# A change to a kernel

A Trainium2 kernel in raw Bass. Each change is traced through the code before it is run; then its result is given, and at the end why.

## The inputs

From the reference program:

~~~python
kernel_name = 'mk_xattn_ffn_d1_seqx_r8_71bc03'
~~~

The reference program's inputs, by name, type and shape:

~~~text
x: float32 [16, 128, 128]
ctx_1024: float32 [16, 128, 128]
L0_xattn_Wq: float32 [8, 64]
L0_xattn_bq: float32 [64]
L0_xattn_Wk: float32 [8, 64]
L0_xattn_bk: float32 [64]
L0_xattn_Wv: float32 [8, 64]
L0_xattn_bv: float32 [64]
L0_xattn_Wo: float32 [1024, 128]
L0_xattn_bo: float32 [128]
L0_ffn_router_w: float32 [128, 8]
L0_ffn_wv: float32 [8, 128, 512]
L0_ffn_sv: float32 [8, 1, 512]
L0_ffn_w: float32 [8, 128, 512]
L0_ffn_s: float32 [8, 1, 512]
L0_ffn_w1: float32 [8, 512, 128]
L0_ffn_s1: float32 [8, 1, 128]
~~~

## The kernel

This version passes the check below. Parts that the changes do not touch are left out, as marked.

~~~python
from contextlib import ExitStack
import concourse.bass as bass
from concourse import mybir
ALU = mybir.AluOpType
ACT = mybir.ActivationFunctionType
AX_X = mybir.AxisListType.X
F32 = mybir.dt.float32
I32 = mybir.dt.int32
U32 = mybir.dt.uint32
P = 128
NT = 16
G = 4
NG = NT // G
H = 16
HD = 8
DK = 64
E = 8
F = 512
FC = F // P
TOP = 2
ROWW = P + 2
TOKENS = NT * P
REGION = TOKENS + P
TILES = (TOP * TOKENS + E * (P - 1)) // P
SPARE = TOP * G
assert SPARE >= TILES - TOP * TOKENS // P
# ... lines 27 to 32 stand in the diff
EPS = 1e-5
SCALE = DK ** -0.5
def xattn_moe_kernel(nc, x, ctx, Wq, bq, Wk, bk, Wv, bv, Wo, bo, router_w, wv, sv, w, s, w1, s1, out):
    stack = ExitStack()
    with stack:
        def sb(name, shape, dt=F32):
            return stack.enter_context(nc.sbuf_tensor(name, shape, dt))
        def sem(name):
            return stack.enter_context(nc.semaphore(name))
        bank = [stack.enter_context(nc.psum_tensor(f"bank{i}", [P, 512], F32)) for i in range(8)]
        halves = {"at": 256}
        def in_bank7(*shape):
            many = 1
            for n in shape:
                many *= n
            at = slice(halves["at"], halves["at"] + many)
            halves["at"] += many
            assert halves["at"] <= 512
            if len(shape) == 1:
# ... lines 52 to 59 stand in the diff
        ones = sb("ones", [P, P])
        before = sb("before", [P, P])
        head_mask = sb("head_mask", [P, H])
        minus_half = sb("minus_half", [P, NT])
# ... lines 64 to 70 stand in the diff
        q9 = sb("q9", [HD + 1, DK])
# ... lines 72 to 87 left out
        x_sb = sb("x_sb", [P, NT, P])
# ... lines 89 to 92 left out
        rstd = sb("rstd", [P, NT])
        shift = sb("shift", [P, NT])
        vtmp = sb("vtmp", [P, NT])
        xn = sb("xn", [P, 2, P])
        xnT = sb("xnT", [P, G, P])
# ... lines 98 to 107 left out
        mv2 = sb("mv2", [P, NT, 2])
# ... lines 109 to 114 stand in the diff
        dest = sb("dest", [P, NT, TOP])
        gates_of = [sb(f"gates{b}", [P, G, TOP]) for b in range(2)]
# ... lines 117 to 119 left out
        order = sb("order", [P, G, E], U32)
# ... lines 121 to 128 stand in the diff
        n_tiles = sb("n_tiles", [P, E])
# ... lines 130 to 143 left out
        g_sb = sb("g_sb", [P, E * F])
        v_sb = sb("v_sb", [P, E * F])
        g_scale = sb("g_scale", [P, E * F])
        w1_sb = sb("w1_sb", [P, E * F])
        xs = sb("xs", [P, XB, ROWW])
        xsT = sb("xsT", [P, 2, P])
        g_tile = sb("g_tile", [P, 2, F])
        v_tile = sb("v_tile", [P, 2, F])
        yo = sb("yo", [P, XB, P])
        sv_rows = sb("sv_rows", [E * FC, P])
        sv_col = sb("sv_col", [P, E * FC])
# ... lines 155 to 165 left out
        ld_wv, ld_wg, ld_gs, ld_w1, ld_s1 = (sem(n) for n in ("ld_wv", "ld_wg", "ld_gs", "ld_w1", "ld_s1"))
# ... lines 167 to 172 left out
        xn_ready, xnT_psum, xnT_ready = sem("xn_ready"), sem("xnT_psum"), sem("xnT_ready")
        q_psum, qk_ready = sem("q_psum"), sem("qk_ready")
        sT_psum, sT_ready = sem("sT_psum"), sem("sT_ready")
        s_psum, max_ready, s_shifted = sem("s_psum"), sem("max_ready"), sem("s_shifted")
        p_ready, sum_ready, inv_ready, p_normed = (sem(n) for n in ("p_ready", "sum_ready", "inv_ready", "p_normed"))
# ... lines 178 to 184 stand in the diff
        rows_ready, xn2T_psum, xn2T_ready, logits_psum = (
            sem(n) for n in ("rows_ready", "xn2T_psum", "xn2T_ready", "logits_psum"))
        logits_shifted, logits_exp, picked_ready, gates_ready, rank_psum, pos_ready = (
            sem(n) for n in ("logits_shifted", "logits_exp", "picked_ready", "gates_ready", "rank_psum", "pos_ready"))
        route_step = sem("route_step")
        scattered = [sem(f"scattered{g}") for g in range(NG)]
        counts_psum, counts_read, table_step, early_ready, table_ready, spared = (
            sem(n) for n in ("counts_psum", "counts_read", "table_step", "early_ready", "table_ready", "spared"))
        prefilled = [sem(f"prefilled{g}") for g in range(NG)]
        xs_loaded = [sem(f"xs_loaded{b}") for b in range(XB)]
        y_sent = [sem(f"y_sent{b}") for b in range(XB)]
        xsT_psum, xsT_ready, gate_psum, val_psum = (
            sem(n) for n in ("xsT_psum", "xsT_ready", "gate_psum", "val_psum"))
        g_tile_ready, v_tile_ready = sem("g_tile_ready"), sem("v_tile_ready")
        act_ready, hid_ready, y_psum, yo_ready = (sem(n) for n in ("act_ready", "hid_ready", "y_psum", "yo_ready"))
# ... lines 200 to 216 stand in the diff
                return None
            return t, (AHEAD + j - lag) % 2
        def quarter_of(j, lag):
            return (AHEAD + j - lag) % G
        def q_bank(b):
            return bank[1 + 4 * b]
        def group_at(g, j, lag):
            if (AHEAD + j - lag) % G:
# ... lines 225 to 232 stand in the diff
            return not isinstance(t, int) or t >= 2
# ... lines 234 to 238 left out
        def values(eng, t, b, g0, g1):
            many = g1 - g0
            keys = ctx_sb[:, t, :].rearrange("p (g i) -> p g i", g=H)
            return eng.tensor_tensor(pv[:, b, g0:g1, :, :],
                                     probs[:, b, :, g0:g1].rearrange("p h g -> p g h").unsqueeze(3).to_broadcast([P, many, H, HD]),
                                     keys[:, g0:g1, :].unsqueeze(2).to_broadcast([P, many, H, HD]), ALU.mult)
# ... lines 245 to 270 left out
        with nc.Block() as block:
# ... lines 272 to 332 left out
            def _(pool):
                last_row, last_dest = pool.to_reg(ROWS - 1), pool.to_reg(TOP * TOKENS - 1)
                steps = [0]
                def built(ins):
                    steps[0] += 1
                    ins.then_inc(pool_set, 1)
                    pool.wait_ge(pool_set, steps[0])
                built(pool.memset(ident[:, :], 0.0))
                built(pool.affine_select(out=ident[:, :], in_=ident[:, :], compare_op=ALU.not_equal, fill=1.0,
                                         base=0, pattern=[[-1, P]], channel_multiplier=1))
                built(pool.memset(head_mask[:, :], SCALE))
                built(pool.affine_select(out=head_mask[:, :], in_=head_mask[:, :], compare_op=ALU.is_ge, fill=0.0,
                                         base=0, pattern=[[-HD, H]], channel_multiplier=1))
                built(pool.affine_select(out=head_mask[:, :], in_=head_mask[:, :], compare_op=ALU.is_ge, fill=0.0,
# ... lines 347 to 363 stand in the diff
                built(pool.memset(pad_rows[:, :, :], 0.0))
                built(pool.iota(pad_rows[:, :, P].bitcast(I32), pattern=[[0, G]], base=NOWHERE, channel_multiplier=0))
# ... lines 366 to 369 left out
                for g in range(NG):
# ... lines 371 to 381 left out
                    pool.tensor_tensor(shift[:, at], ones[:, at], vtmp[:, at], ALU.subtract).then_inc(ln1_shift, 1)
                def second_rstd(n, first=0, end=G, done=None):
                    done = n + 1 if done is None else done
                    at, of = slice(n * G + first, n * G + end), slice(first, end)
                    pool.wait_ge(mv2_ready, n * G + end)
# ... lines 387 to 393 stand in the diff
                def step(g, j):
                    if a := group_at(g, j, NORM):
                        second_rstd(a[0])
                    a = tile_at(g, j, 1)
                    if a and a[0] < NT - 1:
# ... lines 399 to 401 left out
                        pool.wait_ge(p_normed, t + 1)
# ... lines 403 to 420 stand in the diff
                        pool.wait_ge(rows_ready, (n + 2) * TOP)
                        pool.wait_ge(meta_ready, (n + 1) * 2)
                        pool.wait_ge(pos_ready, n + 2)
                    rows, pos = rows_of[last_group(n)], pos_of[last_group(n)]
                    for m in range(first, end):
                        if n >= EARLY_G and m and m % 2 == 0:
                            pool.wait_ge(scattered[n], 16 * m)
                        pool.indirect_dma_start(
                            out=routed[:, :],
                            out_offset=bass.IndirectOffsetOnAxis(ap=pos[:, m % TOP, m // TOP:m // TOP + 1], axis=0),
                            in_=rows[:, m // TOP, m % TOP, :], in_offset=None,
# ... lines 432 to 440 stand in the diff
                scatters(NG - 2, 1, G * TOP)
                scatters(NG - 1, 0, G * TOP)
# ... lines 443 to 452 left out
            def _(act):
# ... lines 454 to 463 left out
                def turn(g):
                    at = slice(g * G, g * G + G)
                    act.wait_ge(ld_ctx[g], 16)
                    nc.scalar.copy(ctx_ig[:, at, :, :],
                                   ctx_sb[:, at, :].rearrange("p t (h i) -> p t i h", h=H)).then_inc(ctx_turned, 1)
# ... lines 469 to 484 stand in the diff
                        if first_on(t):
                            act.wait_ge(s_psum, t)
# ... lines 487 to 517 stand in the diff
                        gates_in(a[0])
                def z_turned(t):
                    act.wait_ge(zT_psum, t + 1)
                    if second_on(t):
                        act.wait_ge(o_psum, t - 1)
# ... lines 523 to 529 stand in the diff
                    nc.scalar.copy(rows[:, :, :, P + 1], gates[:, :, :]).then_inc(meta_ready, 1)
# ... lines 531 to 544 left out
                def turned(n):
                    act.wait_ge(xn2T_psum, n + 2)
                    act.wait_ge(logits_psum, n + 1)
                    nc.scalar.copy(xn2T[:, :, :].rearrange("p t n -> p (t n)"), bank[6][:, :]).then_inc(xn2T_ready, 1)
                def rows_but_gates(n):
# ... lines 550 to 554 left out
                    for k in range(TOP):
                        nc.scalar.copy(rows[:, :, k, 0:P], xn2[:, :, :]).then_inc(rows_ready, 1)
                    nc.scalar.copy(rows_i[:, :, :, P], dest[:, bass.ds(n * G, G), :]).then_inc(meta_ready, 1)
# ... lines 558 to 573 stand in the diff
                def gelu(t, c):
                    act.wait_ge(gate_psum, t + 1)
                    if second_on(t):
                        act.wait_ge(hid_ready, t - 1)
                    nc.scalar.activation(act_sb[:, c % 2, :], bank[1 + c % 2][:, :],
# ... lines 579 to 624 stand in the diff
            @block.tensor
            def _(pe):
                pe.sem_inc(logits_psum, 1)
                pe.sem_inc(xn2T_psum, 1)
# ... lines 629 to 637 stand in the diff
                nc.tensor.transpose(bank[0][0:DK, 0:HD + 1], q9[:, :], ident[0:HD + 1, 0:HD + 1])
                nc.tensor.transpose(bank[0][0:DK, 16:17 + HD], k9[:, :], ident[0:HD + 1, 0:HD + 1])
                nc.tensor.transpose(bank[0][:, 32:33 + HD], v9[:, :], ident[0:HD + 1, 0:HD + 1]).then_inc(setup_pe, 1)
# ... lines 641 to 656 left out
                def value_turned():
                    pe.wait_ge(setup_dve, 4)
                    nc.tensor.transpose(bank[7][:, 0:P], o_projT[:, :], ident[:, :])
# ... lines 660 to 665 stand in the diff
                        if second_on(t):
                            pe.wait_ge(qk_ready, t - 1)
                        elif t == 0:
                            pe.wait_ge(setup_dve, 3)
# ... lines 670 to 687 stand in the diff
                            pe.wait_ge(sT_ready, t)
                        pe.wait_ge(qk_ready, t + 1)
                        for c in range(2):
                            part = bank[2][:, c * P:(c + 1) * P]
                            for i in range(HD):
# ... lines 693 to 702 stand in the diff
                                         q_proj[:, HD, :].unsqueeze(2).to_broadcast([P, H, H]), start=True, stop=False)
# ... lines 704 to 709 left out
                    if a := tile_at(g, j, 0):
                        t, b = a
                        pe.wait_ge(sT_ready, t + 1)
                        for c in range(2):
# ... lines 714 to 733 stand in the diff
                        mm = nc.tensor.matmul(bank[4][:, 0:P], pv[:, t % 2, key, :, :].rearrange("p h i -> p (h i)"), ident[:, :],
                                              start=(key == 0), stop=(key == H - 1), is_transpose=True)
                    mm.then_inc(zT_psum, 1)
                def output_sum(t):
                    pe.wait_ge(zT_ready, t + 1)
                    o = bank[4][:, P:2 * P]
                    nc.tensor.matmul(o, zT[:, t % 2, :], o_proj[:, :], start=True, stop=False)
                    nc.tensor.matmul(o, ones[0:HD + 1, :], out_bias[:, :], start=False, stop=False)
                    nc.tensor.matmul(o, ident[:, :], x_sb[:, t, :], start=False, stop=True).then_inc(o_psum, 1)
                def second_turn(n):
                    pe.wait_ge(xn2T_ready, n + 1)
                    for m in range(G):
                        pe.wait_ge(xn2_ready, n * G + (m + 1))
                        mm = nc.tensor.transpose(bank[6][:, m * P:m * P + P], xn2[:, m, :], ident[:, :])
                    mm.then_inc(xn2T_psum, 1)
# ... lines 749 to 756 left out
                    mm.then_inc(logits_psum, 1)
# ... lines 758 to 773 stand in the diff
                        pe.wait_ge(early_ready if t == 0 else table_ready, 1)
                    return pe.value_load(w_off[0:1, bass.ds(t, 1)], min_val=0, max_val=(E - 1) * F)
                def turn_rows(t, c, r):
                    pe.wait_ge(xs_loaded[c % XB], uses(r, c) * 16)
                    if first_on(t):
                        pe.wait_ge(xsT_ready, t)
                    nc.tensor.transpose(bank[0][:, 0:P], xs[:, c % XB, 0:P], ident[:, :]).then_inc(xsT_psum, 1)
# ... lines 781 to 812 left out
                def ffn(i, k):
# ... lines 814 to 817 left out
                    if a := ffn_tile(i, k, 0, (0,)):
# ... lines 819 to 828 stand in the diff
                products(0, 0)
# ... lines 830 to 850 left out
            def _(dve):
                v = nc.vector
                chain = [0]
                def small(ins):
                    chain[0] += 1
                    ins.then_inc(setup_step, 1)
# ... lines 857 to 863 stand in the diff
                    dve.wait_ge(ld_x[g], 16)
                    for t in range(g * G, g * G + G):
                        v.bn_stats(stats[:, t, :], x_sb[:, t, :]).then_inc(ln1_stats, 1)
# ... lines 867 to 896 left out
                def output_projection():
                    dve.wait_ge(setup_pe, 4)
                    v.tensor_copy(out_bias[0:HD, :], bank[7][0:HD, P:2 * P])
                    v.tensor_copy(expert_col, expert_no[:, :, :])
                    v.tensor_copy(o_proj[:, :], bank[7][:, 0:P])
                    v.tensor_copy(sv_col[:, :], bank[6][:, 0:E * FC]).then_inc(sv_ready, 1)
                CHAIN = 14
                def step(g, j):
                    if a := tile_at(g, j, 0):
                        t, b = a
                        if isinstance(t, int) and t in (0, G):
# ... lines 908 to 917 left out
                    if a := tile_at(g, j, 1):
# ... lines 919 to 923 left out
                        if a[0] == 1:
# ... lines 925 to 932 stand in the diff
                        positions(a[0])
# ... lines 934 to 936 left out
                def maximum(t):
                    b = t % 2
                    dve.wait_ge(s_psum, t + 1)
                    scores = bank[3][:, 0:H * H].rearrange("p (h g) -> p h g", h=H)
                    v.tensor_reduce(neg_max[:, b, :], scores, AX_X, ALU.max, negate=True).then_inc(max_ready, 1)
                    dve.wait_ge(max_ready, t + 1)
                    if second_on(t):
                        dve.wait_ge(p_ready, t - 1)
                    v.tensor_tensor(shifted[:, b, :, :], scores,
                                    neg_max[:, b, :].unsqueeze(2).to_broadcast([P, H, H]), ALU.add).then_inc(s_shifted, 1)
                def value_share(t, first=POOL_KEYS):
                    dve.wait_ge(p_normed, t + 1)
                    if second_on(t):
                        dve.wait_ge(zT_psum, t - 1)
                    values(v, t, t % 2, first, H).then_inc(pv_dve, 1)
                def normalise(t):
# ... lines 953 to 958 left out
                    v.tensor_tensor(probs[:, b, :, :], probs[:, b, :, :],
                                    rowinv[:, b, :].unsqueeze(2).to_broadcast([P, H, H]), ALU.mult).then_inc(p_normed, 1)
# ... lines 961 to 967 stand in the diff
                    return x.unsqueeze(2).to_broadcast
                def choices(n):
                    logits = bank[7][:, 0:G * E].rearrange("p (t e) -> p t e", t=G)
                    dve.wait_ge(logits_psum, n + 2)
                    v.memset(pause_dve[:, 1:2], 0.0)
                    for m in range(G):
                        v.max(top8[:, m, :], logits[:, m, :]).then_inc(route_step, 1)
                    dve.wait_ge(route_step, n * CHAIN + 4)
                    v.tensor_copy(best, top8[:, :, 0]).then_inc(route_step, 1)
                    v.tensor_tensor(r2[:, :, 0:E], logits, wide(top8[:, :, 0])([P, G, E]), ALU.subtract)
                    dve.wait_ge(route_step, n * CHAIN + 5)
                    v.tensor_tensor(r2[:, :, E:], top8[:, :, 0:TOP], wide(best)([P, G, TOP]),
                                    ALU.subtract).then_inc(logits_shifted, 1)
                    for m in range(G):
                        v.max_index(order[:, m, :], top8[:, m, :], logits[:, m, :]).then_inc(route_step, 1)
                    dve.wait_ge(route_step, n * CHAIN + 9)
                    v.tensor_tensor(pick[:, :, :, :], expert_col.unsqueeze(1).to_broadcast([P, TOP, G, E]),
# ... lines 985 to 991 stand in the diff
                    if not last_group(n) and n:
# ... lines 993 to 1008 stand in the diff
                    dve.wait_ge(route_step, n * CHAIN + 14)
                    v.tensor_copy(pos[:, :, :], place).then_inc(pos_ready, 1)
                    dve.wait_ge(carry_ready, n + 1)
                tab = [0]
                def table(ins):
# ... lines 1014 to 1057 left out
                def late_rows():
# ... lines 1059 to 1071 stand in the diff
                    if second_on(t):
                        dve.wait_ge(y_psum, t - 1)
                    v.tensor_tensor(hid[:, c % 2, :], bank[3 + c % 2][:, :], act_sb[:, c % 2, :],
                                    ALU.mult).then_inc(hid_ready, 1)
                def gated(t, c):
# ... lines 1077 to 1080 left out
                    v.scalar_tensor_tensor(yo[:, c % XB, :], y_bank(t, c)[:, 0:P], xs[:, c % XB, P + 1:P + 2],
# ... lines 1082 to 1122 stand in the diff
                gated(4, 4)
# ... lines 1124 to 1156 left out
~~~

## The check

Each version is built for the chip and then run in the instruction-level simulator with its race detector on. The run must end, and the outputs must be finite and agree with the reference within bounds. A version can fail by a data race, a semaphore race, a deadlock, NaN or inf, wrong values, a read of memory that it has not written, or a refusal by the build. The simulator fills memory that was never written with NaN and refuses most reads of bytes that still belong to an earlier tile.

## Change 1, to the kernel above

~~~diff
--- before.py
+++ after.py
@@ -27,6 +27,7 @@
 EARLY_G = NG // 2
 EARLY = -(-(TOP * TOKENS * EARLY_G // NG - E * (P - 1)) // P)
 LEFT = TILES - EARLY
+assert REGION % P == 0
 ROWS = E * REGION + SPARE * P
 NOWHERE = 1 << 20
 XB = 12
@@ -52,8 +53,7 @@
                 return bank[7][:, at]
             return bank[7][:, at].rearrange("p (a b) -> p a b", a=shape[0])
         expert_col, best = in_bank7(G, E), in_bank7(G)
-        r_sum, r_inv = in_bank7(G), in_bank7(G)
-        group_sum, slot, place = in_bank7(E), in_bank7(G, E), in_bank7(TOP, G)
+        r_sum, r_inv, place = in_bank7(G), in_bank7(G), in_bank7(TOP, G)
         routed = nc.dram_tensor("routed", [ROWS, ROWW], F32, kind="Internal").ap()
         expert_out = nc.dram_tensor("expert_out", [TOP * TOKENS, P], F32, kind="Internal").ap()
         ident = sb("ident", [P, P])
@@ -64,7 +64,6 @@
         eps = sb("eps", [P, NT])
         pause_dve, pause_act = sb("pause_dve", [P, 2]), sb("pause_act", [P, 1])
         expert_no = sb("expert_no", [P, G, E])
-        region0 = sb("region0", [P, G, E])
         tile_edges = sb("tile_edges", [P, E, NT])
         tile_no = sb("tile_no", [P, TILES, E])
         pad_rows = sb("pad_rows", [P, G, ROWW])
@@ -109,6 +108,9 @@
         vtmp2 = sb("vtmp2", [P, G])
         centre2 = sb("centre2", [P, G])
         minus_one = sb("minus_one", [P, G])
+        root_p = sb("root_p", [P, G])
+        sum2 = sb("sum2", [P, NT])
+        squares = sb("squares", [P, 2, P])
         rstd2 = sb("rstd2", [P, G])
         shift2 = sb("shift2", [P, G])
         rows_of = [sb(f"rows{b}", [P, G, TOP, ROWW]) for b in range(2)]
@@ -121,8 +123,7 @@
         r2 = sb("r2", [P, G, E + TOP])
         r3 = sb("r3", [P, G, E + TOP])
         pick = sb("pick", [P, TOP, G, E])
-        picked = sb("picked", [P, G, E])
-        carry = sb("carry", [P, E])
+        picked_of = [sb(f"picked{b}", [P, G + 1, E]) for b in range(2)]
         slot_of = sb("slot_of", [P, TOP, G, E])
         pos_of = [sb(f"pos{b}", [P, TOP, G], I32) for b in range(2)]
         over = sb("over", [P, E, NT])
@@ -178,7 +179,8 @@
         pv_pool, pv_dve = sem("pv_pool"), sem("pv_dve")
         zT_psum, zT_ready, o_psum, x2_ready = (sem(n) for n in ("zT_psum", "zT_ready", "o_psum", "x2_ready"))
         sv_ready = sem("sv_ready")
-        st2_ready, w1_scaled, g_scaled = sem("st2_ready"), sem("w1_scaled"), sem("g_scaled")
+        st2_ready, w1_scaled = sem("st2_ready"), sem("w1_scaled")
+        mean2_ready = sem("mean2_ready")
         mv2_ready, eps2_ready, rstd2_ready, centre2_ready, shift2_ready = (
             sem(n) for n in ("mv2_ready", "eps2_ready", "rstd2_ready", "centre2_ready", "shift2_ready"))
         xn2_ready, carry_ready, meta_ready = sem("xn2_ready"), sem("carry_ready"), sem("meta_ready")
@@ -200,17 +202,14 @@
         CHUNKS = [(0, 4), (4, 4), (8, 4), (12, 3), (15, 1)]
         got_rows = [sem(f"got_rows{n}") for n in range(len(CHUNKS))]
         pair_sum, fin_ready, stored = sem("pair_sum"), sem("fin_ready"), sem("stored")
-        POOL_SET, EPS_SET = 17, 8
-        SHARE = E * FC // (G * (NG - 2))
+        POOL_SET, EPS_SET = 18, 9
+        SHARE, SHARE_FROM = 3, 2
         AHEAD = 2
         POOL_KEYS = 11
         NORM, LOGITS, PLACES = 6, 7, 8
         EARLY_TABLE = EARLY_G * G + 3
-        LAST_POOL_KEYS = 6
-        def sends(n):
-            return {9: 3, 10: 6, 11: G * TOP} if n < EARLY_G - 1 else {8: 2, 9: 5, 10: G * TOP}
-        GATES_SCALED = (0, 0, 0, 0, 2, 1, 1, 2, 2)
-        assert sum(GATES_SCALED) == E
+        ACT_STATS = NT - G
+        SENDS = {8: 3, 9: 5, 10: G * TOP}
         def tile_at(g, j, lag):
             t = g * G + (AHEAD + j - lag)
             if isinstance(t, int) and not 0 <= t < NT:
@@ -225,8 +224,10 @@
                 return None
             n = g + (AHEAD + j - lag) // G
             return None if isinstance(n, int) and not 0 <= n < NG else (n,)
-        def inner(g):
-            return 1 <= g < NG - 1
+        def picked_at(n):
+            return picked_of[n % 2][:, 0:G, :]
+        def carry_at(n):
+            return picked_of[n % 2][:, G, :]
         def last_group(n):
             return isinstance(n, int) and n == NG - 1
         def second_on(t):
@@ -347,17 +348,18 @@
                                          base=HD - 1, pattern=[[HD, H]], channel_multiplier=-1))
                 built(pool.memset(minus_half[:, :], -0.5))
                 built(pool.memset(minus_one[:, :], -1.0))
+                built(pool.memset(root_p[:, :], float(P) ** 0.5))
                 built(pool.memset(eps[:, :], EPS))
                 built(pool.memset(ones[:, :], 1.0))
                 built(pool.affine_select(out=before[:, :], in_=ones[:, :], compare_op=ALU.is_ge, fill=0.0,
                                          base=-1, pattern=[[1, P]], channel_multiplier=-1))
                 built(pool.iota(expert_no[:, :, :], pattern=[[0, G], [1, E]], base=0, channel_multiplier=0,
                                 allow_small_or_imprecise_dtypes=True))
-                built(pool.iota(region0[:, :, :], pattern=[[0, G], [REGION, E]], base=0, channel_multiplier=0,
+                built(pool.iota(carry_at(0), pattern=[[REGION // P, E]], base=0, channel_multiplier=0,
                                 allow_small_or_imprecise_dtypes=True))
                 built(pool.iota(dest[:, :, :], pattern=[[TOP * P, NT], [1, TOP]], base=0, channel_multiplier=TOP,
                                 allow_small_or_imprecise_dtypes=True))
-                built(pool.iota(tile_edges[:, :, :], pattern=[[0, E], [P, NT]], base=0, channel_multiplier=0,
+                built(pool.iota(tile_edges[:, :, :], pattern=[[REGION, E], [P, NT]], base=0, channel_multiplier=0,
                                 allow_small_or_imprecise_dtypes=True))
                 built(pool.iota(tile_no[:, :, :], pattern=[[1, TILES], [0, E]], base=0, channel_multiplier=0,
                                 allow_small_or_imprecise_dtypes=True))
@@ -387,7 +389,7 @@
                     pool.tensor_tensor(vtmp2[:, of], mv2[:, at, 1], eps[:, of], ALU.add).then_inc(eps2_ready, 1)
                     pool.wait_ge(eps2_ready, done)
                     pool.tensor_tensor(rstd2[:, of], vtmp2[:, of], minus_half[:, of], ALU.pow).then_inc(rstd2_ready, 1)
-                    pool.tensor_tensor(centre2[:, of], mv2[:, at, 0], minus_one[:, of], ALU.mult).then_inc(centre2_ready, 1)
+                    pool.tensor_tensor(centre2[:, of], mv2[:, at, 0], (minus_one if n == NG - 1 else root_p)[:, of], ALU.mult).then_inc(centre2_ready, 1)
                     pool.wait_ge(rstd2_ready, done)
                     pool.wait_ge(centre2_ready, done)
                     pool.tensor_tensor(shift2[:, of], centre2[:, of], rstd2[:, of], ALU.mult).then_inc(shift2_ready, 1)
@@ -403,18 +405,10 @@
                         if second_on(t):
                             pool.wait_ge(zT_psum, t - 1)
                         values(pool, t, b, 0, POOL_KEYS).then_inc(pv_pool, 1)
-                    first, last = (sum(GATES_SCALED[n] for n in range(len(GATES_SCALED)) if n < AHEAD + G * g + j + d) for d in (0, 1))
-                    for c in range(first, last):
-                        cols = slice(c * F, c * F + F)
-                        if c == 0:
-                            pool.wait_ge(ld_wg, 16)
-                            pool.wait_ge(ld_gs, 16)
-                        pool.tensor_tensor(g_sb[:, cols], g_sb[:, cols], g_scale[:, cols], ALU.mult).then_inc(g_scaled, 1)
                     for lag in range(PLACES, PLACES + G):
                         if a := group_at(g, j, lag):
-                            to_send = sends(a[0])
-                            if lag in to_send:
-                                scatters(a[0], to_send.get(lag - 1, 0), to_send[lag])
+                            if lag in SENDS:
+                                scatters(a[0], SENDS.get(lag - 1, 0), SENDS[lag])
                 def scatters(n, first, end):
                     if first == 0:
                         pool.wait_ge(prefilled[n], 16)
@@ -432,9 +426,6 @@
                             bounds_check=last_row).then_inc(scattered[n], 16)
                 for t in STEADY:
                     step(t // G, t % G)
-                pool.wait_ge(p_normed, NT)
-                pool.wait_ge(zT_psum, NT - 2)
-                values(pool, NT - 1, (NT - 1) % 2, 0, LAST_POOL_KEYS).then_inc(pv_pool, 1)
                 scatters(NG - 2, 0, 1)
                 second_rstd(NG - 1, 0, G - 1, NG)
                 second_rstd(NG - 1, G - 1, G, NG + 1)
@@ -469,16 +460,40 @@
                 def load_gelu():
                     nc.scalar.activation(pause_act[:, :], eps[:, 0:1], ACT.Gelu_apprx_tanh)
                 def step(g, j):
+                    now = g * G + j
+                    if a := tile_at(g, j, 3):
+                        residual(a[0])
                     if a := tile_at(g, j, -2):
                         t, b = a
-                        if isinstance(t, int) and t % G == 0:
+                        if t % G == 0:
                             act.wait_ge(ln1_shift, t // G + 1)
                         if second_on(t):
                             act.wait_ge(xnT_psum, t - 1)
-                        nc.scalar.activation(xn[:, b, :], x_sb[:, t, :], ACT.Identity, scale=rstd[:, bass.ds(t, 1)],
-                                             bias=shift[:, bass.ds(t, 1)]).then_inc(xn_ready, 1)
+                        nc.scalar.activation(xn[:, b, :], x_sb[:, t, :], ACT.Identity, scale=rstd[:, t:t + 1],
+                                             bias=shift[:, t:t + 1]).then_inc(xn_ready, 1)
+                    if a := tile_at(g, j, 3):
+                        second_mean(a[0])
+                    if now == SHARE_FROM:
+                        act.wait_ge(ld_w1, 16)
+                        act.wait_ge(sv_ready, 1)
+                    first = max(now - SHARE_FROM, 0) * SHARE
+                    for c in range(first, min(first + SHARE, E * FC) if now >= SHARE_FROM else 0):
+                        chunk = w1_sb[:, c * P:c * P + P]
+                        nc.scalar.activation(chunk, chunk, ACT.Copy, scale=sv_col[:, c:c + 1]).then_inc(w1_scaled, 1)
+                    if a := tile_at(g, j, 3):
+                        second_squares(a[0])
+                    if a := group_at(g, j, PLACES):
+                        logits_exponentials(a[0])
                     if a := tile_at(g, j, 1):
                         exponentials(a[0])
+                    if a := tile_at(g, j, -2):
+                        t, b = a
+                        act.wait_ge(xnT_psum, t + 1)
+                        if t >= G:
+                            act.wait_ge(s_psum, t - (G - 1))
+                        nc.scalar.copy(xnT[:, quarter_of(j, -2), :], bank[0][:, 0:P]).then_inc(xnT_ready, 1)
+                    if a := group_at(g, j, LOGITS):
+                        turned(a[0])
                     if a := tile_at(g, j, 0):
                         t, b = a
                         act.wait_ge(sT_psum, t + 1)
@@ -487,31 +502,12 @@
                         nc.scalar.copy(scoresT[:, :, :].rearrange("p c t -> p (c t)"),
                                        bank[2][:, 0:2 * P]).then_inc(sT_ready, 1)
                     for n, turns in enumerate(((-1, 0), (-1, 3), (0, 0), (0, 1))):
-                        if isinstance(g, int) and (g, j) == turns:
+                        if (g, j) == turns:
                             turn(n)
-                    if a := group_at(g, j, LOGITS):
-                        turned(a[0])
-                    if a := group_at(g, j, PLACES):
-                        logits_exponentials(a[0])
-                    if inner(g):
-                        share = (g - 1) * (G * SHARE) + j * SHARE
-                        for c in range(SHARE):
-                            chunk = w1_sb[:, bass.ds((share + c) * P, P)]
-                            nc.scalar.activation(chunk, chunk, ACT.Copy, scale=sv_col[:, bass.ds(share + c, 1)]).then_inc(w1_scaled, 1)
-                    elif (g, j) == (0, G - 1):
-                        act.wait_ge(ld_w1, 16)
-                        act.wait_ge(sv_ready, 1)
-                    if a := tile_at(g, j, -2):
-                        t, b = a
-                        act.wait_ge(xnT_psum, t + 1)
-                        if not isinstance(t, int) or t >= G:
-                            act.wait_ge(s_psum, t - (G - 1))
-                        nc.scalar.copy(xnT[:, quarter_of(j, -2), :], bank[0][:, 0:P]).then_inc(xnT_ready, 1)
                     if a := group_at(g, j, PLACES):
                         rows_but_gates(a[0])
                     if a := tile_at(g, j, 2):
                         z_turned(a[0])
-                        residual(a[0])
                     if a := group_at(g, j, NORM):
                         normed(a[0])
                     if a := group_at(g, j, PLACES):
@@ -523,7 +519,21 @@
                     nc.scalar.copy(zT[:, t % 2, :], bank[4][:, 0:P]).then_inc(zT_ready, 1)
                 def residual(t):
                     act.wait_ge(o_psum, t + 1)
-                    nc.scalar.copy(x_sb[:, t, :], bank[4][:, P:2 * P]).then_inc(x2_ready, 1)
+                    if t >= ACT_STATS:
+                        nc.scalar.copy(x_sb[:, t, :], bank[4][:, P:2 * P]).then_inc(x2_ready, 1)
+                    else:
+                        nc.scalar.activation(x_sb[:, t, :], bank[4][:, P:2 * P], ACT.Copy,
+                                             accum_out=sum2[:, t:t + 1]).then_inc(x2_ready, 1)
+                def second_mean(t):
+                    if t < ACT_STATS:
+                        act.wait_ge(x2_ready, t + 1)
+                        nc.scalar.activation(mv2[:, t, 0:1], sum2[:, t:t + 1], ACT.Copy,
+                                             scale=-float(P) ** -1.5).then_inc(mean2_ready, 1)
+                def second_squares(t):
+                    if t < ACT_STATS:
+                        act.wait_ge(mean2_ready, t + 1)
+                        nc.scalar.activation(squares[:, t % 2, :], x_sb[:, t, :], ACT.Square, scale=float(P) ** -0.5,
+                                             bias=mv2[:, t, 0:1], accum_out=mv2[:, t, 1:2]).then_inc(mv2_ready, 1)
                 def gates_in(n):
                     rows, gates = rows_of[last_group(n)], gates_of[last_group(n)]
                     act.wait_ge(gates_ready, n + 1)
@@ -558,16 +568,16 @@
                 def logits_exponentials(n):
                     act.wait_ge(logits_shifted, n + 1)
                     nc.scalar.activation(r3[:, :, :], r2[:, :, :], ACT.Exp).then_inc(logits_exp, 1)
-                def gate_weights(t, c):
+                def value_weights(t, c):
                     if isinstance(t, int) and t == 0:
                         act.wait_ge(early_ready, 1)
-                        act.wait_ge(g_scaled, E)
+                        act.wait_ge(ld_wv, 16)
                     if isinstance(t, int) and t == EARLY:
                         act.wait_ge(table_ready, 1)
                     at = act.value_load(w_off[0:1, bass.ds(t, 1)], min_val=0, max_val=(E - 1) * F)
                     if second_on(t):
                         act.wait_ge(val_psum, t - 1)
-                    nc.scalar.copy(g_tile[:, c % 2, :], g_sb[:, bass.ds(at, F)]).then_inc(g_tile_ready, 1)
+                    nc.scalar.copy(v_tile[:, c % 2, :], v_sb[:, bass.ds(at, F)]).then_inc(v_tile_ready, 1)
                 def rows_turned(t, c):
                     act.wait_ge(xsT_psum, t + 1)
                     nc.scalar.copy(xsT[:, c % 2, :], bank[0][:, 0:P]).then_inc(xsT_ready, 1)
@@ -579,46 +589,47 @@
                                          ACT.Gelu_apprx_tanh).then_inc(act_ready, 1)
                 def ffn(i, k):
                     if a := ffn_tile(i, k, 2, (2,)):
-                        gate_weights(*a[:2])
+                        value_weights(*a[:2])
                         rows_turned(*a[:2])
                     if a := ffn_tile(i, k, 1, (1,)):
                         gelu(*a[:2])
                 for t in STEADY:
                     step(t // G, t % G)
+                logits_exponentials(NG - 2)
+                residual(NT - 3)
                 exponentials(NT - 1)
-                logits_exponentials(NG - 2)
-                gate_weights(0, 0)
+                value_weights(0, 0)
                 z_turned(NT - 2)
                 rows_but_gates(NG - 2)
                 residual(NT - 2)
                 rows_turned(0, 0)
                 load_gelu()
+                z_turned(NT - 1)
                 gates_in(NG - 2)
-                z_turned(NT - 1)
-                gate_weights(1, 1)
+                value_weights(1, 1)
                 residual(NT - 1)
                 rows_turned(1, 1)
                 gelu(0, 0)
                 normed(NG - 1, 0, G - 1, NG)
                 normed(NG - 1, G - 1, G, NG + 1)
-                gate_weights(2, 2)
+                value_weights(2, 2)
                 gelu(1, 1)
                 rows_turned(2, 2)
                 turned(NG - 1)
-                gate_weights(3, 3)
+                value_weights(3, 3)
                 rows_turned(3, 3)
                 rows_but_gates(NG - 1)
                 logits_exponentials(NG - 1)
                 load_gelu()
                 gelu(2, 2)
                 gates_in(NG - 1)
-                gate_weights(4, 4)
+                value_weights(4, 4)
                 rows_turned(4, 4)
                 gelu(3, 3)
-                gate_weights(5, 5)
+                value_weights(5, 5)
                 rows_turned(5, 5)
                 gelu(4, 4)
-                gate_weights(6, 6)
+                value_weights(6, 6)
                 rows_turned(6, 6)
                 gelu(5, 5)
                 ffn_steps(act, ffn, 4)
@@ -629,9 +640,6 @@
                 def keep_warm(many):
                     for _ in range(many):
                         nc.tensor.matmul(bank[7][:, 0:P], ident[:, :], ident[:, :], start=True, stop=True)
-                def fill(many):
-                    for _ in range(many):
-                        nc.tensor.matmul(bank[0][:, P:2 * P], ident[:, :], ident[:, :], start=True, stop=True)
                 pe.wait_ge(pool_set, 2)
                 keep_warm(9)
                 pe.wait_ge(ld_small, 16 * len(SMALL))
@@ -660,6 +668,8 @@
                     nc.tensor.transpose(bank[7][0:HD, P:2 * P], out_biasT[:, :], ident[:, :]).then_inc(setup_pe, 1)
                 def step(g, j):
                     t_now = g * G + j
+                    if a := tile_at(g, j, 3):
+                        output_sum(a[0])
                     if a := tile_at(g, j, -1):
                         t, b = a
                         pe.wait_ge(xnT_ready, t + 1)
@@ -670,18 +680,20 @@
                         nc.tensor.matmul(q_bank(b)[:, 0:P], xnT[:, quarter_of(j, -1), :],
                                          q_proj[:, 0:HD, :].rearrange("p i h -> p (i h)"),
                                          start=True, stop=True).then_inc(q_psum, 1)
-                    if isinstance(g, int) and (g, j) == (-1, AHEAD):
+                    if (g, j) == (-1, AHEAD):
                         value_product()
                     if a := tile_at(g, j, -2):
                         t, b = a
-                        if t >= G:
-                            fill(1)
                         pe.wait_ge(xn_ready, t + 1)
                         if first_on(t):
                             pe.wait_ge(xnT_ready, t)
                         nc.tensor.transpose(bank[0][:, 0:P], xn[:, b, :], ident[:, :]).then_inc(xnT_psum, 1)
-                        if isinstance(t, int) and t < 2:
+                        if t < 2:
                             keep_warm(2)
+                    if a := group_at(g, j, LOGITS):
+                        second_turn(a[0])
+                    if t_now == EARLY_TABLE:
+                        counts(EARLY_G)
                     if a := tile_at(g, j, 0):
                         t, b = a
                         if first_on(t):
@@ -693,10 +705,6 @@
                                 mm = nc.tensor.matmul(part, qk[:, b, i, c * P:(c + 1) * P], ident[:, :],
                                                       start=(i == 0), stop=(i == HD - 1), is_transpose=True)
                         mm.then_inc(sT_psum, 1)
-                    if a := group_at(g, j, LOGITS):
-                        second_turn(a[0])
-                    if a := tile_at(g, j, 0):
-                        t, b = a
                         if first_on(t):
                             pe.wait_ge(s_shifted, t)
                         nc.tensor.matmul(bank[3][:, 0:H * H], xnT[:, quarter_of(j, 0), :],
@@ -714,20 +722,17 @@
                             mm = nc.tensor.matmul(bank[3][:, c * P:(c + 1) * P], scoresT[:, c, :], ident[:, :],
                                                   start=False, stop=(c == 1), is_transpose=True)
                         mm.then_inc(s_psum, 1)
-                    if a := tile_at(g, j, 2):
-                        output_sum(a[0])
-                    if t_now == EARLY_TABLE:
-                        counts(EARLY_G)
-                    if isinstance(g, int) and (g, j) == (-1, 3):
+                    if (g, j) == (-1, 3):
                         value_turned()
-                    if isinstance(g, int) and (g, j) == (0, G - 1):
+                    if (g, j) == (0, G - 1):
                         pe.wait_ge(ld_router, 16)
                 def value_sum(t):
                     if not first_on(t):
                         pe.wait_ge(sv_ready, 1)
                         pe.wait_ge(ld_bo, 16)
                     pe.wait_ge(pv_dve, t + 1)
-                    pe.wait_ge(pv_pool, t + 1)
+                    if t < NT - 1:
+                        pe.wait_ge(pv_pool, t + 1)
                     if first_on(t):
                         pe.wait_ge(x2_ready, t)
                     for key in range(H):
@@ -758,16 +763,16 @@
                 def places(n):
                     pe.wait_ge(picked_ready, n + 1)
                     rank = bank[7][:, 64:64 + G * E]
-                    flat = picked[:, :, :].rearrange("p t e -> p (t e)")
+                    flat = picked_at(n).rearrange("p t e -> p (t e)")
                     nc.tensor.matmul(rank, before[:, :], flat, start=True, stop=False)
                     for m in range(1, G):
                         nc.tensor.matmul(rank[:, m * E:], ones[:, :], flat[:, 0:(G - m) * E], start=False, stop=False)
-                    nc.tensor.matmul(rank, ones[:, :], carry[:, :].unsqueeze(1).to_broadcast([P, G, E]),
+                    nc.tensor.matmul(rank, ones[:, :], carry_at(n).unsqueeze(1).to_broadcast([P, G, E]),
                                      start=False, stop=True).then_inc(rank_psum, 1)
                 def counts(groups):
                     pe.wait_ge(carry_ready, groups)
                     pe.wait_ge(pos_ready, groups + 1)
-                    nc.tensor.matmul(bank[7][:, 128:128 + E], ones[:, :], carry[:, :], start=True, stop=True).then_inc(counts_psum, 1)
+                    nc.tensor.matmul(bank[7][:, 128:128 + E], ones[:, :], carry_at(groups), start=True, stop=True).then_inc(counts_psum, 1)
                 found = {}
                 def weights_of(t):
                     if isinstance(t, int) and t in (0, EARLY):
@@ -819,10 +824,11 @@
                         down(*a[:2])
                 for t in STEADY:
                     step(t // G, t % G)
+                output_sum(NT - 3)
+                places(NG - 2)
                 value_sum(NT - 2)
-                places(NG - 2)
+                turn_rows(0, 0, 0)
                 output_sum(NT - 2)
-                turn_rows(0, 0, 0)
                 value_sum(NT - 1)
                 turn_rows(1, 1, 0)
                 output_sum(NT - 1)
@@ -857,7 +863,6 @@
                     dve.wait_ge(setup_step, chain[0])
                 dve.sem_inc(pos_ready, 1)
                 small(v.memset(wv2[:, :], 0.0))
-                small(v.memset(carry[:, :], 0.0))
                 small(v.memset(early_end[:, 0:1], 0.0))
                 small(v.memset(early[:, E:], 0.0))
                 def statistics(g):
@@ -925,8 +930,6 @@
                             output_projection()
                     if a := tile_at(g, j, 2):
                         value_share(a[0])
-                    if a := tile_at(g, j, 3):
-                        second_statistics(a[0])
                     if a := tile_at(g, j, 1):
                         normalise(a[0])
                     if a := group_at(g, j, PLACES):
@@ -961,7 +964,7 @@
                 def second_statistics(t):
                     dve.wait_ge(x2_ready, t + 1)
                     v.bn_stats(stats2[:, t % G, :], x_sb[:, t, :]).then_inc(st2_ready, 1)
-                    dve.wait_ge(st2_ready, t + 1)
+                    dve.wait_ge(st2_ready, t - ACT_STATS + 1)
                     v.memset(pause_dve[:, 0:1], 0.0)
                     v.bn_aggr(mv2[:, t, :], stats2[:, t % G, :]).then_inc(mv2_ready, 1)
                 def wide(x):
@@ -985,7 +988,7 @@
                                     order[:, :, 0:TOP].rearrange("p t k -> p k t").unsqueeze(3).to_broadcast([P, TOP, G, E]),
                                     ALU.is_equal).then_inc(route_step, 1)
                     dve.wait_ge(route_step, n * CHAIN + 10)
-                    v.tensor_reduce(picked[:, :, :].rearrange("p t e -> p (t e)"),
+                    v.tensor_reduce(picked_at(n).rearrange("p t e -> p (t e)"),
                                     pick[:, :, :, :].rearrange("p k t e -> p (t e) k"), AX_X, ALU.add).then_inc(picked_ready, 1)
                 def positions(n):
                     gates, pos = gates_of[last_group(n)], pos_of[last_group(n)]
@@ -993,16 +996,15 @@
                         dve.wait_ge(scattered[n - 1], SENT)
                     dve.wait_ge(rank_psum, n + 1)
                     dve.wait_ge(logits_exp, n + 1)
-                    v.tensor_reduce(r_sum, r3[:, :, 0:E], AX_X, ALU.add)
+                    v.tensor_reduce(r_sum, r3[:, :, 0:E], AX_X, ALU.add).then_inc(route_step, 1)
                     dve.wait_ge(picked_ready, n + 1)
-                    v.tensor_reduce(group_sum, picked[:, :, :].rearrange("p t e -> p e t"), AX_X, ALU.add)
+                    v.tensor_reduce(carry_at(n + 1), picked_of[n % 2][:, :, :].rearrange("p t e -> p e t"),
+                                    AX_X, ALU.add).then_inc(carry_ready, 1)
                     rank = bank[7][:, 64:64 + G * E].rearrange("p (t e) -> p t e", t=G)
-                    v.tensor_tensor(slot, rank, region0[:, :, :], ALU.add).then_inc(route_step, 1)
+                    v.tensor_tensor(slot_of[:, :, :, :], pick[:, :, :, :],
+                                    rank.unsqueeze(1).to_broadcast([P, TOP, G, E]), ALU.mult).then_inc(route_step, 1)
                     dve.wait_ge(route_step, n * CHAIN + 11)
-                    v.tensor_tensor(slot_of[:, :, :, :], pick[:, :, :, :],
-                                    slot.unsqueeze(1).to_broadcast([P, TOP, G, E]), ALU.mult).then_inc(route_step, 1)
                     v.reciprocal(r_inv, r_sum).then_inc(route_step, 1)
-                    v.tensor_tensor(carry[:, :], carry[:, :], group_sum, ALU.add).then_inc(carry_ready, 1)
                     dve.wait_ge(route_step, n * CHAIN + 13)
                     v.tensor_reduce(place, slot_of[:, :, :, :], AX_X, ALU.add).then_inc(route_step, 1)
                     v.tensor_tensor(gates[:, :, :], r3[:, :, E:], wide(r_inv)([P, G, TOP]), ALU.mult).then_inc(gates_ready, 1)
@@ -1059,13 +1061,15 @@
                     jumps_of(late, LEFT)
                     v.scalar_tensor_tensor(row_off[:, late], left_no[:, :], float(P), tile_row[:, late],
                                            ALU.mult, ALU.add).then_inc(table_ready, 1)
-                def value_weights(t, c):
+                def gate_weights(t, c):
                     if isinstance(t, int) and t == 0:
-                        dve.wait_ge(ld_wv, 16)
+                        dve.wait_ge(ld_wg, 16)
+                        dve.wait_ge(ld_gs, 16)
                     at = dve.value_load(w_off[0:1, bass.ds(t, 1)], min_val=0, max_val=(E - 1) * F)
                     if second_on(t):
-                        dve.wait_ge(val_psum, t - 1)
-                    v.tensor_copy(v_tile[:, c % 2, :], v_sb[:, bass.ds(at, F)]).then_inc(v_tile_ready, 1)
+                        dve.wait_ge(gate_psum, t - 1)
+                    v.tensor_tensor(g_tile[:, c % 2, :], g_sb[:, bass.ds(at, F)], g_scale[:, bass.ds(at, F)],
+                                    ALU.mult).then_inc(g_tile_ready, 1)
                 def hidden(t, c):
                     dve.wait_ge(val_psum, t + 1)
                     dve.wait_ge(act_ready, t + 1)
@@ -1082,41 +1086,42 @@
                                            s1_sb[:, bass.ds(off, P)], ALU.mult, ALU.mult).then_inc(yo_ready, 1)
                 def ffn(i, k):
                     if a := ffn_tile(i, k, 2, (2,)):
-                        value_weights(*a[:2])
+                        gate_weights(*a[:2])
                     if a := ffn_tile(i, k, 1, (1,)):
                         hidden(*a[:2])
                     if a := ffn_tile(i, k, 0, (0,)):
                         gated(*a[:2])
                 for t in STEADY:
                     step(t // G, t % G)
+                choices(NG - 2)
+                maximum(NT - 1)
                 value_share(NT - 2)
-                value_weights(0, 0)
-                maximum(NT - 1)
-                choices(NG - 2)
                 normalise(NT - 1)
-                value_share(NT - 1, LAST_POOL_KEYS)
+                gate_weights(0, 0)
+                value_share(NT - 1, 0)
                 positions(NG - 2)
+                second_statistics(NT - 4)
                 second_statistics(NT - 3)
                 second_statistics(NT - 2)
-                value_weights(1, 1)
+                gate_weights(1, 1)
                 second_statistics(NT - 1)
                 hidden(0, 0)
-                value_weights(2, 2)
+                gate_weights(2, 2)
                 left_table()
                 hidden(1, 1)
-                value_weights(3, 3)
+                gate_weights(3, 3)
                 gated(0, 0)
                 choices(NG - 1)
                 hidden(2, 2)
-                value_weights(4, 4)
+                gate_weights(4, 4)
                 positions(NG - 1)
                 gated(1, 1)
                 hidden(3, 3)
-                value_weights(5, 5)
+                gate_weights(5, 5)
                 gated(2, 2)
                 late_tiles()
                 hidden(4, 4)
-                value_weights(6, 6)
+                gate_weights(6, 6)
                 gated(3, 3)
                 experts_of(late, LEFT)
                 hidden(5, 5)
~~~

### Trace

1. The hunks in order.
- Constants: assert on REGION. `slot` and `group_sum` leave bank 7; `region0` goes; `root_p`, `sum2`, `squares` arrive.
- `picked` and `carry` become `picked_of[2]` with G+1 rows.
- Semaphores: `g_scaled` out, `mean2_ready` in. POOL_SET 18, EPS_SET 9, SHARE 3, ACT_STATS, SENDS.
- Pool: `root_p` memset, iota into `carry_at(0)`, shifted `tile_edges`, `centre2` factor, gate scaling removed, tile 15's share removed.
- Scalar: new step order, residual with accumulator, second mean and squares, w1 chunks, `value_weights`.
- Tensor: `fill` removed, `output_sum` at lag 3, `second_turn` and `counts` earlier, `pv_pool` wait skipped for tile 15, epilogue reordered.
- Vector: carry memset gone, statistics only for tiles 12 to 15, new `positions`, `gate_weights`, epilogue reordered.

2. Setup counts. The `built` calls are ident 2, head_mask 3 (5), minus_half 6, minus_one 7, root_p 8, eps 9, ones 10, before 11, expert_no 12, carry 13, dest 14, tile_edges 15, tile_no 16, pad_rows 17, and its iota 18. EPS_SET 9 and POOL_SET 18 both match. The carry memset was in the self-counting `small` chain, so that chain adjusts itself.

3. Does the seeded carry give the right slot? REGION = 2048+128 = 2176, and REGION // P = 17. Every partition holds 17e; the `ones` matmul sums 128 of them to 2176e, the old `region0`. The largest slot is near 17300, exact in fp32. `tile_edges` gets the same 2176e, so a comparison of counts with edges is unchanged. The table lines 1014 to 1057 are left out; they must use the counts only through that difference, which cannot be checked.

4. Buffer turns for carry. `positions(n)` reduces all five rows of `picked_of[n%2]` into row G of the other buffer, giving carry(n+1).
- n=0: reads buffer 0 with the iota seed, writes buffer 1 row 4.
- n=1: writes buffer 0 row 4. Its reader on Tensor, `places(0)`, has finished, as the wait `rank_psum >= 2` shows; Vector's own read in `positions(0)` is covered by the wait on `carry_ready` that ends it.
- n=3: writes buffer 0 row 4 again. `counts(2)` read it at step 11, before the early table could be built.

`places(n)` waits only for `picked_ready`. Does that cover carry(n)? `positions(n-1)` ends with `dve.wait_ge(carry_ready, n)`, before `choices(n)`, so it does. For n=0 the writer is the pool, and the Vector wait on `pool_set` is in left-out lines; `expert_no` (12) needs nearly the same wait.

5. `route_step`, CHAIN 14. `choices` makes 4+1+4+1 = 10. `positions` makes r_sum 11, slot_of 12, r_inv 13, place 14. `r_inv` waits for 11 (r_sum), `place` and gates for 13, pos for 14. Each read has its producer. `slot_of` has pick in SBUF and rank in PSUM, one PSUM input, which is legal. Bank 7's last accesses finish before `pos_ready`.

6. Step indices. Lag L gives tile now+2-L. The epilogue begins with tile 14 at lag 2, so now runs from -4 to 13. Lag 3 covers tiles 0 to 12, and tile 13 is served by `output_sum(NT - 3)` and `residual(NT - 3)`.

7. Statistics. `sum2` is the row sum, and mv2[0] = -sum·P^-1.5 = -mean/√P. Square(x/√P - mean/√P) summed is the variance. `centre2` = mv2[0]·√P = -mean for groups 0 to 2. Group 3 is tiles 12 to 15, all from `bn_aggr`, with `minus_one`. The signs and the split at ACT_STATS = 12 agree. The reads of `sum2` and `mv2` follow `x2_ready` and `mean2_ready` waits, needed even on one engine. The [P,1] bias and the accumulator output are forms the Trainium skill lists for this engine ("ScalarE: Activation LUTs").

8. Can two engines' increments of `mv2_ready` be confused? Scalar gives 12 and Vector 4. The pool's wait for 12 needs `second_squares(11)`, in step 12. Vector's first increment waits for `x2_ready >= 13`, from `residual(12)` in step 13, later in the same Scalar queue, which is strict FIFO. So Vector's increments come after all twelve. `st2_ready` counts t-11: 1 to 4, correct.

9. Cycles in the steady part. At step s: Tensor `output_sum(s-1)` needs `z_turned(s-1)` from Scalar step s-1. Scalar `residual(s-1)` follows it, then xn for tile s+4, which the Tensor transpose waits for after `output_sum`. At s=4n+4 the pool waits for `second_squares(4n+3)`; Scalar reaches that without this step's pool work, since `value_sum(4n+4)` uses pool step 4n+3. `normed(n)` is later in the step. At s=4n+5 `second_turn` needs `normed(n)` from the step before, and `turned` comes before the scoresT copy, which nothing ahead of it on Tensor needs.
At s=4n+6 `logits_exponentials` precedes `exponentials(s+1)` and needs `choices(n)`. The call of `choices` is in left-out lines. The Vector epilogue has choices, maximum, share, normalise; with that order in the loop there is no cycle.
`counts(2)` at step 11 needs `positions(1)` of step 10, which closes.

10. Bank 4: `value_sum(t)` waits for `x2_ready >= t`, `output_sum` for `zT_ready`. With lag 3, `output_sum(s-1)` comes before `value_sum(s)`. No overlap appears.

11. w1: steps 2 to 11 do 3 chunks each (30), step 12 does 2, and step 13's range(33, 32) is empty: 32 = E·FC. `sv_ready` comes from Vector step 0, before Scalar step 2.

12. Tile 15's values. `value_share(15, 0)` writes all 16 keys after `zT_psum >= 14`, so tile 13 of the same half has been read. The pool writes up to tile 14, giving `pv_pool` 15, and `value_sum(15)` skips that wait.

13. FFN weights. `g_tile` is now written by Vector after `ld_wg`, `ld_gs` and `gate_psum >= t-1`, i.e. gate of t-2 read. `v_tile` is written by Scalar after `ld_wv` and `val_psum >= t-1`. Raw `g_sb` times `g_scale` is applied once, the pool scaling being gone.

14. Epilogue. Scalar does logits_exponentials(2), residual(13), exponentials(15), z_turned(14), residual(14), rows_turned(0), z_turned(15), gates_in(2). Tensor does output_sum(13), places(2), value_sum(14), turn_rows(0), output_sum(14), value_sum(15). Vector `positions(2)` follows value_share(15), and gates_in follows z_turned(15). `turn_rows(0)` needs early rows only, groups 0 and 1, whose sends end at steps 8 and 12. SENDS give 0-3, 3-5, 5-8, all eight. No cycle.

15. Space grows by about 1.2 KiB per partition; the total cannot be formed.

16. Weighing: no fault was followed to an end. The riskiest new access is the shared `mv2_ready` with Scalar's mv2, closed by `dve.wait_ge(x2_ready, t + 1)` and queue order. Remaining doubt lies in the unseen table lines and the place of `choices`. The forecast is a pass.

Verdict before the run: it passes the check (chance of passing: 80 in 100).

### Result

The version passed the check. It also gave the right result on a Trainium2 chip.

## Why change 1 passed

A near version failed with a data race:

~~~text
RaceCondition: Single-core race (core 0)
READ(bank7) without proper synchronization with prior op WRITE(bank7) which is DVE instruction #121, but this READ is only synchronized with DVE instructions through #119.
Prior Instruction I-4690 : DVE TensorReduce wait:S[logits_exp]>=1 out=[dt.float32@bank7_set+292:[[512, 128], [1, 4]]] in=[dt.float32@r3_set:[[40, 128], [10, 4], [1, 8]]] op=AluOpType.add axis=AxisListType.X 
Current Instruction I-4694 : DVE Reciprocal out=[dt.float32@bank7_set+296:[[512, 128], [1, 4]]] in=[dt.float32@bank7_set+292:[[512, 128], [1, 4]]]  update:S[route_step]++1
~~~

From that version to this one:

~~~diff
--- before.py
+++ after.py
@@ -906,5 +906,5 @@
                     v.tensor_copy(o_proj[:, :], bank[7][:, 0:P])
                     v.tensor_copy(sv_col[:, :], bank[6][:, 0:E * FC]).then_inc(sv_ready, 1)
-                CHAIN = 13
+                CHAIN = 14
                 def step(g, j):
                     if a := tile_at(g, j, 0):
@@ -997,5 +997,5 @@
                     dve.wait_ge(rank_psum, n + 1)
                     dve.wait_ge(logits_exp, n + 1)
-                    v.tensor_reduce(r_sum, r3[:, :, 0:E], AX_X, ALU.add)
+                    v.tensor_reduce(r_sum, r3[:, :, 0:E], AX_X, ALU.add).then_inc(route_step, 1)
                     dve.wait_ge(picked_ready, n + 1)
                     v.tensor_reduce(carry_at(n + 1), picked_of[n % 2][:, :, :].rearrange("p t e -> p e t"),
@@ -1004,9 +1004,10 @@
                     v.tensor_tensor(slot_of[:, :, :, :], pick[:, :, :, :],
                                     rank.unsqueeze(1).to_broadcast([P, TOP, G, E]), ALU.mult).then_inc(route_step, 1)
+                    dve.wait_ge(route_step, n * CHAIN + 11)
                     v.reciprocal(r_inv, r_sum).then_inc(route_step, 1)
-                    dve.wait_ge(route_step, n * CHAIN + 12)
+                    dve.wait_ge(route_step, n * CHAIN + 13)
                     v.tensor_reduce(place, slot_of[:, :, :, :], AX_X, ALU.add).then_inc(route_step, 1)
                     v.tensor_tensor(gates[:, :, :], r3[:, :, E:], wide(r_inv)([P, G, TOP]), ALU.mult).then_inc(gates_ready, 1)
-                    dve.wait_ge(route_step, n * CHAIN + 13)
+                    dve.wait_ge(route_step, n * CHAIN + 14)
                     v.tensor_copy(pos[:, :, :], place).then_inc(pos_ready, 1)
                     dve.wait_ge(carry_ready, n + 1)
~~~

The easiest place to break was `positions`, where removing `slot` took away the increment that used to cover `r_sum`. In the kernel before the change, `v.tensor_tensor(slot, ...)` came after the `r_sum` reduction and raised `route_step`. The wait for `n * CHAIN + 11` therefore covered both.

Here `r_sum` carries its own `.then_inc(route_step, 1)`, and `dve.wait_ge(route_step, n * CHAIN + 11)` stands directly before `v.reciprocal(r_inv, r_sum)`. `choices` gives 10 counts; `r_sum`, `slot_of`, `r_inv` and `place` make 14, which is CHAIN.

The near version had neither the increment nor that wait, and used CHAIN 13. Its message names exactly this pair: I-4690, a TensorReduce writing bank7 at +292, and I-4694, a Reciprocal reading it, synchronised only through #119 while the writer is #121.

The rule comes from the message and from the Trainium skill's VectorE page: issue order on that engine does not make a read after a write safe. The same page measured that one intervening Vector instruction removes the stale read. In the near version the carry reduction and the `slot_of` product stand between the pair, so harm on the chip is unclear and not run.

The trace in hindsight. The forecast was right. Step 5 decided it: "`r_inv` waits for 11 (r_sum)" names the protecting line, and its counts 10 and 14 recount correctly. Step 16 ranked `mv2_ready` as riskiest; the near version shows a nearer risk in the `r_sum` pair.

Step 15 is slightly false: "about 1.2 KiB". Added are 1024 + 64 + 16 + 320 bytes, removed 128 + 128 + 32, so the printed tensors grow by 1136 bytes, about 1.1 KiB.

Steps resting on left-out lines include 3 (table code), 4 (Vector's wait on `pool_set`), 6 (the range of STEADY) and 9 (the call of `choices`). The pass settles these doubts for the check, and the right chip result shows no harm there.

To carry over. When a merge or removal deletes a Vector instruction that carried an increment, list every earlier unsignalled write its wait also covered, then recount the chain constant and each threshold.
